# A change to a kernel

A Trainium2 kernel in raw Bass. Each change is traced through the code before it is run; then its result is given, and at the end why.

## The inputs

The reference program's inputs, by name, type and shape:

~~~text
x: float32 [8, 128, 512]
ctx_4096: float32 [8, 128, 512]
L0_attn_w_in: float32 [1284, 512]
L0_attn_conv_w: float32 [768, 4]
L0_attn_conv_b: float32 [768]
L0_attn_A_log: float32 [4]
L0_attn_D: float32 [4]
L0_attn_dt_bias: float32 [4]
L0_attn_w_out: float32 [512, 512]
L0_attn_ln1_w: float32 [512]
L0_attn_ln2_w: float32 [512]
L0_attn_gate_w: float32 [1792, 512]
L0_attn_up_w: float32 [1792, 512]
L0_attn_down_w: float32 [512, 1792]
L0_ffn_W_up: float32 [512, 512]
L0_ffn_gate_w: float32 [4, 512]
L0_ffn_expert_bias: float32 [4]
L0_ffn_lora_A: float32 [4, 8, 512]
L0_ffn_lora_B: float32 [4, 512, 8]
~~~

## The kernel

This version passes the check below. Parts that the changes do not touch are left out, as marked.

~~~python
from contextlib import ExitStack
import concourse.bass as bass
# ... lines 3 to 8 stand in the diff
AX = mybir.AxisListType
LN_EXP = "natural_log_exp_and_others"
P = 128
D = 512
DC = D // P
B = 8
L = 128
TOK = B * L
HALF = TOK // 2
HB = B // 2
H = 4
INTER = 1792
NM = INTER // P
E = 4
RANK = 8
EPS = 1e-5
FUTURE = 1e30
CH = 1024
N_IN = 11
N_CONV = 6
IN_CHUNKS = (N_IN + 1) // 2
# ... lines 30 to 36 stand in the diff
    + tuple((m, hf) for m in range(4, N_IN) for hf in range(2))
CONV_ORDER = tuple((m, hf) for m, hf in IN_ORDER if 1 <= m <= N_CONV)
N_TAPS = 4
DT_LO = 32
N_CONST = 7
# ... lines 42 to 48 stand in the diff
    with es:
        def sb(name, shape, dt=F32):
# ... lines 51 to 69 stand in the diff
        xT = big[:, 8192:9216]
        bT = big[:, 9216:10240]
        dI = big[:, 10240:10752].rearrange("p (h q) -> p h q", h=H)
# ... lines 73 to 78 left out
        hid = big[:, :].rearrange("p (t n) -> p t n", t=B)
        hn = tmp[:, 0:1024].rearrange("p (b n) -> p b n", b=2)
# ... lines 81 to 89 left out
        x2T = tmp[:, 2560:3072]
# ... lines 91 to 121 left out
        bank = [es.enter_context(nc.psum_tensor(f"bank{i}", [P, D], F32)) for i in range(8)]
# ... lines 123 to 125 left out
        raw_in = [sem(f"raw_in{i}") for i in range(RAW)]
# ... lines 127 to 130 left out
        vec_setup = sem("vec_setup")
        idle_ok = sem("idle_ok")
        expa_ok = sem("expa_ok")
# ... lines 134 to 140 stand in the diff
        sp_rest, sp_sum, sp_abs, sp_relu, sp_exp, sp_ln = sem("sp_rest"), sem("sp_sum"), sem("sp_abs"), sem("sp_relu"), sem("sp_exp"), sem("sp_ln")
        dt_ok, a_ok, cs_ok = sem("dt_ok"), sem("a_ok"), sem("cs_ok")
        cv_init, cv_tap, cv_done = sem("cv_init"), sem("cv_tap"), sem("cv_done")
        s1_done, xb_ok, dec_exp = sem("s1_done"), sem("xb_ok"), sem("dec_exp")
        att_ok, attd_ok, y_ps, y_gated = sem("att_ok"), sem("attd_ok"), sem("y_ps"), sem("y_gated")
        y_hi, y_lo = sem("y_hi"), sem("y_lo")
        op_done, h_ok, hx_ok = sem("op_done"), sem("h_ok"), sem("hx_ok")
# ... lines 148 to 153 stand in the diff
            [sem(f"ln{i}_{what}") for i in (1, 2, 3)] for what in ("u", "st", "mv", "log", "rs", "out"))
        q_ps, q_ok, sc_ps, mx_ok, ex_ok = sem("q_ps"), sem("q_ok"), sem("sc_ps"), sem("mx_ok"), sem("ex_ok")
        rinv_ok, exT_ps, exT_ok, pv_ps = sem("rinv_ok"), sem("exT_ps"), sem("exT_ok"), sem("pv_ps")
        x2_ps, x2_ok, x2_hi, x2_lo = sem("x2_ps"), sem("x2_ok"), sem("x2_hi"), sem("x2_lo")
        route_ps, lg_step, z_step, zm_ok = sem("route_ps"), sem("lg_step"), sem("z_step"), sem("zm_ok")
        zmT_ps, zmT_ok, ffn_ps = sem("zmT_ps"), sem("zmT_ok"), sem("ffn_ps")
        block = es.enter_context(nc.Block())
        def tok(b):
# ... lines 162 to 167 stand in the diff
            return ap.rearrange("p (c q) -> p c q", c=DC)
        def context(t):
            return (big[:, bass.ds(t * (NM * P), D)], big[:, bass.ds(t * (NM * P) + D, D)])
        @block.sync
        def _(sp):
            def load_chunk(n):
                sp.dma_start(raw[:, raw_slot(n), :], wstream[n]).then_inc(raw_in[raw_slot(n)], 16)
# ... lines 175 to 186 left out
            load_chunk(2)
            for dst, src in ((dsk[:, :], d_skip.partition_broadcast(P)),
                             (ln2r, ln2_w.partition_broadcast(P)), (ga[:, :, :], gate_lora),
# ... lines 190 to 210 stand in the diff
                    sp.wait_ge(ctx_in[t % 2], 32 * (t // 2))
                keyT, key = context(t)
                sp.dma_start(keyT, ctxT[t]).then_inc(ctx_in[t % 2], 16)
# ... lines 214 to 216 left out
        def _(pool):
# ... lines 218 to 232 left out
            def lo_part(n, dst, hi):
                pool.wait_ge(w_hi, n + 1)
                pool.tensor_tensor(dst, raw[:, raw_slot(n), :], hi.bitcast(F32), ALU.subtract).then_inc(w_lo, 1)
# ... lines 236 to 262 left out
            def residual(b):
                pool.wait_ge(h_ok, b + 1)
                pool.tensor_tensor(rows[:, b, :], rows[:, b, :], acc[:, b % 2, :], ALU.add).then_inc(hx_ok, 1)
# ... lines 266 to 272 stand in the diff
                if b >= 1:
                    residual(b - 1)
# ... lines 275 to 285 stand in the diff
            return IN_ORDER.index(CONV_ORDER[i])
# ... lines 287 to 289 left out
        def three_pass(pe, ps, a_hi, a_lo, b_hi, b_lo, first, last):
            pe.matmul(ps, a_hi, b_lo, start=first, stop=False)
            pe.matmul(ps, a_hi, b_hi, start=False, stop=False)
            return pe.matmul(ps, a_lo, b_hi, start=False, stop=last)
        @block.tensor
        def _(pe):
# ... lines 296 to 365 left out
            def out_proj(b):
# ... lines 367 to 369 left out
                pe.wait_ge(y_lo, b + 1)
                if b >= 2:
# ... lines 372 to 384 stand in the diff
            def gate_up(par, hf, parts=(0, 1)):
                for g in parts:
                    for c in range(DC):
# ... lines 388 to 394 stand in the diff
                for _ in range(count):
                    pe.matmul(bank[bk][:, :], weights, values, start=True, stop=True)
# ... lines 397 to 423 left out
            for b in range(B + 1):
# ... lines 425 to 428 left out
                if b == B - 1:
                    pe.wait_ge(w_lo, LOOP_CHUNK)
                    pe.wait_ge(h2_lo, HB)
                    gate_up(0, 0, (0,))
# ... lines 433 to 468 stand in the diff
                pe.wait_ge(ln_out[0], t + 1)
                for c in range(DC):
                    mm = pe.transpose(bank[2][:, bass.ts(c, P)], u1[:, bass.ts(c, P)], ident[:, :])
                mm.then_inc(q_ps, 1)
            def attend(t, par):
                pe.wait_ge(q_ok, t + 1)
                pe.wait_ge(ctx_in[par], 16 * (t + 2 - par))
                keyT, _ = context(t)
                for c in range(DC):
                    mm = pe.matmul(bank[4][:, 0:P], qT[:, bass.ts(c, P)], blocks(keyT)[:, c, :],
# ... lines 479 to 487 left out
            def turn_x2(t, par):
                pe.wait_ge(ln_out[1], t + 1)
                for c in range(DC):
                    mm = pe.transpose(bank[3][:, bass.ts(c, P)], u2[:, par, bass.ts(c, P)], ident[:, :])
                mm.then_inc(x2_ps, 1)
            def route(t, bk=7):
                pe.wait_ge(x2_ok, t + 1)
                for c in range(DC):
                    mm = pe.matmul(bank[bk][:, 0:E + E * RANK], x2T[:, bass.ts(c, P)], ga[:, c, :],
                                   start=(c == 0), stop=(c == DC - 1))
                mm.then_inc(route_ps, 1)
# ... lines 499 to 511 stand in the diff
                pe.transpose(bank[7][:, P:2 * P], zm, ident[:, :]).then_inc(zmT_ps, 1)
            def lora(t, bk=6):
                pe.wait_ge(zmT_ok, t + 1)
                pe.matmul(bank[bk][:, :], zmT[:, :], lbS[:, :], start=False, stop=True).then_inc(ffn_ps, 1)
            def tail(t, par, d=True, a=True, f=True, first_d=False, first_f=False):
# ... lines 517 to 537 left out
                if d:
# ... lines 539 to 545 stand in the diff
            tail(2, 0, first_f=True)
            with pe.Fori(1, B // 2 - 1) as j:
# ... lines 548 to 568 left out
            route(last - 1)
# ... lines 570 to 576 stand in the diff
            base(last, bk=0)
            turn_z(last)
            lora(last, bk=0)
# ... lines 580 to 587 stand in the diff
                    act.wait_ge(ip_done, last_of_chunk(n - 2) + 1)
                hi_part(n, ringS[:, n % 2, 0, :])
# ... lines 590 to 639 left out
            def decay(b):
# ... lines 641 to 645 left out
                for h in range(H):
                    act.activation(dec[:, b % 2, h, :], bank[b % 2][:, bass.ts(h, L)], ACT.Exp,
# ... lines 648 to 661 stand in the diff
                act.wait_ge(raw_in[raw_slot(0)], 16)
                act.activation(ringS[:, 0, 0, q_], raw[:, raw_slot(0), q_], ACT.Copy).then_inc(w0_hi, 1)
# ... lines 664 to 707 left out
            decay(1)
# ... lines 709 to 721 stand in the diff
                    norm2(b - 1)
                if b == 3:
# ... lines 724 to 757 stand in the diff
                act.activation(hidS[:, par, 0, :], big[:, bass.ds(t * (NM * P), NM * P)], ACT.Copy) \
                    .then_inc(hid_hi, 1)
# ... lines 760 to 783 left out
            def tail(t, par, a=True, f=True, g=True, split=True, first_split=False):
# ... lines 785 to 799 left out
                    copy_z(t - 2)
# ... lines 801 to 808 stand in the diff
# ... lines 809 to 834 left out
        def _(v):
# ... lines 836 to 845 left out
            def low(t, src, hi_ready, done):
                v.wait_ge(hi_ready, t + 1)
                v.tensor_tensor(token_cols(t, 1), blocks(src), token_cols(t, 0).bitcast(F32),
                                ALU.subtract).then_inc(done, 1)
# ... lines 850 to 922 left out
            def gate_y(b):
                v.wait_ge(y_ps, b + 1)
                if b == 0:
# ... lines 926 to 931 stand in the diff
                    v.wait_ge(h2_ps, b - 1)
                v.tensor_tensor(acc[:, b % 2, :], bank[2 + b % 2][:, :], rows[:, b, :], ALU.add).then_inc(h_ok, 1)
            def norm2(b):
                v.wait_ge(rs2, b + 1)
                v.wait_ge(hx_ok, b + 1)
                v.scalar_tensor_tensor(out=acc[:, b % 2, :], in0=acc[:, b % 2, :], scalar=rst[:, 1, b:b + 1],
                                       in1=ln2r, op0=ALU.mult, op1=ALU.mult).then_inc(hn2, 1)
            att(0)
            att(1)
# ... lines 941 to 982 stand in the diff
                                hidS[:, par, 0, :].bitcast(F32), ALU.subtract).then_inc(hid_lo, 1)
# ... lines 984 to 1020 left out
            def add_ffn(t, par, u=u3, bk=6, stored_tiles=None):
                v.wait_ge(ffn_ps, t + 1)
                if stored_tiles is not None:
                    v.wait_ge(stored, 16 * stored_tiles)
# ... lines 1025 to 1034 stand in the diff
            def add_attention(t, par):
# ... lines 1036 to 1041 left out
            def tail(t, par, a=True, f=True, g=True, split=True, first_g=False):
# ... lines 1043 to 1060 left out
                if a:
                    add_attention(t - 1, 1 - par)
                    moments(1, t - 1, u2[:, 1 - par, :])
# ... lines 1064 to 1069 stand in the diff
            tail(4, 0)
            with v.Fori(2, B // 2 - 1) as j:
# ... lines 1072 to 1127 left out
    wstream = np.concatenate([w_in, w_out, ring[0:2], np.stack(loop)])
# ... lines 1129 to 1145 left out
        args.append(nc.dram_tensor(name, a.shape, F32, kind="ExternalInput").ap())
# ... lines 1147 to 1150 left out
~~~

## The check

Each version is built for the chip and then run in the instruction-level simulator with its race detector on. The run must end, and the outputs must be finite and agree with the reference within bounds. A version can fail by a data race, a semaphore race, a deadlock, NaN or inf, wrong values, a read of memory that it has not written, or a refusal by the build. The simulator fills memory that was never written with NaN and refuses most reads of bytes that still belong to an earlier tile. The race detector takes semaphore waits and drains, with what follows from them, as order. Queue order serves between TensorE's matmuls and transposes, except in the row-tile case below; on another engine it does not order a compute instruction's write after an earlier compute instruction's read, whatever the distance. It also counts as data races, when nothing orders them, two engines on one PSUM bank and 32-partition quadrant, reads included; two matmuls from different row tiles of one tiling mode into one bank and quadrant; and two Pool instructions in which different Q7 cores both read or both write the same 16 partitions, the cores being counted from each operand's start partition. A wait on an engine's compute instruction covers its earlier compute instructions. Most reads of SBUF or PSUM bytes last written under another tensor's name are refused, padding included.

## Change 1, to the kernel above

~~~diff
--- before.py
+++ after.py
@@ -3,6 +3,7 @@
 from concourse import mybir
 F32 = mybir.dt.float32
 F32R = mybir.dt.float32r
+U8 = mybir.dt.uint8
 BF16 = mybir.dt.bfloat16
 ALU = mybir.AluOpType
 ACT = mybir.ActivationFunctionType
@@ -30,7 +31,23 @@
 OUT_CHUNK = IN_CHUNKS
 GU_CHUNK = OUT_CHUNK + 2
 LOOP_CHUNK = GU_CHUNK + 2
-RAW = 3
+RAW = 4
+N_GROUP = NM
+G0 = 2
+HALF_K = DC // 2 * P
+B11, B21, B22, T1, T2, T3, T4 = range(7)
+A11, A12, A22, S1, S2, S3, S4 = range(7)
+PRODUCTS = ((A11, B11), (S2, T2), (S1, T1), (S3, T3), (S4, B22), (A22, T4), (A12, B21))
+P1, P6, P5, P7, P3, P4, P2 = range(7)
+WD_SET = tuple(moving for _, moving in PRODUCTS)
+RING = (0, 1, 4, 5, 2, 3, 6, 7)
+GATE_ORDER = (3, 1, 2, 0)
+POOL_WD = (0, 2, 4)
+MOVING_AT = 0
+STATION_AT = MOVING_AT + 7 * 2 * CH
+SIDE_AT = STATION_AT + 7 * CH
+RAW_AT = SIDE_AT + 4 * CH
+ARENA = RAW_AT + RAW * CH
 SEGS = ((0, 8), (8, 10), (10, 12), (12, 14))
 END_SEGS = ((0, 8), (8, 9), (9, 10), (10, 11), (11, 14))
 IN_ORDER = tuple((m, hf) for hf in range(2) for m in range(4)) \
@@ -42,7 +59,15 @@
 def last_of_chunk(n):
     return max(i for i, (m, hf) in enumerate(IN_ORDER) if m // 2 == n)
 def raw_slot(n):
-    return (n - LOOP_CHUNK) % RAW
+    return n % RAW
+def group_load(g):
+    return LOOP_CHUNK - G0 + g
+def wd_load(i):
+    return group_load(N_GROUP) + i
+def base_load(i):
+    return wd_load(NM // 2) + i
+def landed(n):
+    return 16 * (n // RAW + 1)
 def build(nc, x, ctx, ctxT, wstream, conv_w, conv_b, a_log, d_skip, dt_bias, ln1_w, ln2_w,
           gate_lora, expert_bias, lora_b, out):
     es = ExitStack()
@@ -51,19 +76,36 @@
             return es.enter_context(nc.sbuf_tensor(name, shape, dt))
         def sem(name):
             return es.enter_context(nc.semaphore(name))
-        cols_t = sb("cols", [P, 2 * 2 * DC * HALF], F32R)
-        cols = cols_t[:, :].rearrange("p (b s n) -> p b s n", b=2, s=2)
-        colsT = cols_t[:, :].rearrange("p (b s c t) -> p b s c t", b=2, s=2, c=DC)
-        hidS = cols[:, :, :, 0:NM * P]
-        x2S = cols[:, :, :, NM * P:NM * P + 2 * P]
-        wdS_t = sb("wdS", [P, 2 * NM * D], F32R)
-        wdS = wdS_t[:, :].rearrange("p (s n) -> p s n", s=2)
-        ringS_t = sb("ringS", [P, 2 * 2 * CH], F32R)
-        ringS = ringS_t[:, :].rearrange("p (b s n) -> p b s n", b=2, s=2)
+        arena = -(-nc.sbuf_base // 32) * 32
+        sb("arena", [P, 4 * ARENA], U8)
+        def at(name, word, shape, dt=F32):
+            return nc.alloc_sbuf_tensor_at(name, shape, dt, offset=arena + 4 * word)
+        moving_t = at("moving", MOVING_AT, [P, 7 * 2 * CH], F32R)
+        movingS = moving_t[:, :].rearrange("p (m s c n) -> p m s c n", m=7, s=2, c=2)
+        wdS = moving_t[:, :].rearrange("p (m s n) -> p m s n", m=7, s=2)
+        colsT = moving_t[:, 0:2 * 2 * DC * HALF].rearrange("p (b s c t) -> p b s c t", b=2, s=2, c=DC)
+        station_t = at("station", STATION_AT, [P, 2 * 2 * NM * P], F32R)
+        groupS = station_t[:, :].rearrange("p (b s n) -> p b s n", b=2, s=2)
+        hidS = groupS
+        yS = station_t[:, 0:3 * CH].rearrange("p (b s n) -> p b s n", b=3, s=2)
+        ringS = station_t[:, 3 * CH:7 * CH].rearrange("p (b s n) -> p b s n", b=2, s=2)
+        side_t = at("side", SIDE_AT, [P, 4 * CH], F32R)
+        sideS = side_t[:, :].rearrange("p (s n) -> p s n", s=2)
+        side = at("side_f32", SIDE_AT, [P, 4 * CH])
+        raw = at("raw", RAW_AT, [P, RAW, CH])
+        rawS = at("rawS", RAW_AT, [P, RAW * CH], F32R)
+        b12S = rawS[:, 0:2 * CH].rearrange("p (s c n) -> p s c n", s=2, c=2)
+        x2S = rawS[:, CH:2 * CH].rearrange("p (s n) -> p s n", s=2)
         rows = sb("rows", [P, B, D])
         big = sb("big", [P, NM * TOK])
-        raw = sb("raw", [P, RAW, CH])
         tmp = sb("tmp", [P, 7 * D])
+        sums = side[:, 0:CH]
+        sg = tmp[:, 0:4 * D].rearrange("p (k n) -> p k n", k=4)
+        part1 = (tmp[:, 4 * D:5 * D], tmp[:, 5 * D:6 * D])
+        u2u3 = (tmp[:, 6 * D:7 * D], side[:, 4 * D:5 * D])
+        u4 = (side[:, 5 * D:6 * D], side[:, 6 * D:7 * D])
+        c22 = (side[:, 2 * D:3 * D], side[:, 3 * D:4 * D])
+        tf = (tmp[:, 4 * D:6 * D], tmp[:, 4 * D:6 * D], side[:, 2 * D:4 * D], tmp[:, 4 * D:6 * D])
         szT = big[:, 0:4096].rearrange("p (h t) -> p h t", h=H)
         lb = big[0:3 * E * RANK, 0:D]
         cT = big[:, 4096:8192].rearrange("p (h t) -> p h t", h=H)
@@ -134,7 +176,6 @@
         w_hi = sem("w_hi")
         w0_hi, w0_lo, dt_lo = sem("w0_hi"), sem("w0_lo"), sem("dt_lo")
         w_lo = sem("w_lo")
-        ring_lo = sem("ring_lo")
         sq1, lr1, rs1, hn1 = sem("sq1"), sem("lr1"), sem("rs1"), sem("hn1")
         hT_ps, hT_hi, hT_lo = sem("hT_ps"), sem("hT_hi"), sem("hT_lo")
         ip_done, z_done = sem("ip_done"), sem("z_done")
@@ -148,6 +189,15 @@
         sq2, lr2, rs2, hn2 = sem("sq2"), sem("lr2"), sem("rs2"), sem("hn2")
         h2_ps, h2_hi, h2_lo = sem("h2_ps"), sem("h2_hi"), sem("h2_lo")
         gu_done, sg_ok, hid_ok = sem("gu_done"), sem("sg_ok"), sem("hid_ok")
+        t_step, t_diff, t3_ok, t_f32, t_hi, t_lo = sem("t_step"), sem("t_diff"), sem("t3_ok"), sem("t_f32"), sem("t_hi"), sem("t_lo")
+        g_sum, g_hi, g_lo = sem("g_sum"), sem("g_hi"), sem("g_lo")
+        st_done, st_p1, st_u2, st_u4, st_u3 = sem("st_done"), sem("st_p1"), sem("st_u2"), sem("st_u4"), sem("st_u3")
+        st_c22, st_c12, st_c21, st_c11 = sem("st_c22"), sem("st_c12"), sem("st_c21"), sem("st_c11")
+        consumed = (st_p1, st_u2, st_c22, st_u3, st_c12, st_c21, st_c11)
+        gate_ok, up11_ok, up_ok = sem("gate_ok"), sem("up11_ok"), sem("up_ok")
+        wd_hi, wd_lo, wd_lo2 = sem("wd_hi"), sem("wd_lo"), sem("wd_lo2")
+        bw_hi, bw_lo = sem("bw_hi"), sem("bw_lo")
+        hid0_hi, hid0_lo = sem("hid0_hi"), sem("hid0_lo")
         lb_ok = sem("lb_ok")
         hid_hi, hid_lo, down_ps = sem("hid_hi"), sem("hid_lo"), sem("down_ps")
         ln_u, ln_st, ln_mv, ln_log, ln_rs, ln_out = (
@@ -162,6 +212,30 @@
             return bass.ts(b, L)
         def token_cols(t, part):
             return colsT[:, t // HB, part, :, bass.ts(t % HB, P)]
+        def h2_cols(t, part):
+            q = bass.ts(t % HB, P)
+            if t < HB:
+                return (movingS[:, B11:B21 + 1, part, :, q],)
+            return (b12S[:, part, :, q], movingS[:, B22, part, :, q])
+        def h2_src(t, bk):
+            src = bank[bk][:, :].rearrange("p (g c q) -> p g c q", g=2, c=2)
+            return (src,) if t < HB else (src[:, 0, :, :], src[:, 1, :, :])
+        def h2_bank(t):
+            return 4 if t <= HB else t
+        def classic(hf, part, c):
+            if hf == 0:
+                return movingS[:, (B11, B21)[c // 2], part, c % 2, :]
+            return b12S[:, part, c, :] if c < 2 else movingS[:, B22, part, c - 2, :]
+        def t_f32_of(t):
+            return tf[t - HB].rearrange("p (m c q) -> p m c q", m=4, c=2)
+        def t_cols(t, part):
+            return movingS[:, T1:T4 + 1, part, :, bass.ts(t - HB, P)]
+        def hid_block(m, hf):
+            return hid[:, HB * hf:HB * (hf + 1), bass.ts(m, P)]
+        def product_bank(g, n):
+            return bank[RING[(7 * (g - G0) + n) % 8]][:, :]
+        def wd(part, k):
+            return wdS[:, WD_SET[k // 2], part, bass.ts(k % 2, D)]
         def half(hf):
             return bass.ts(hf, HALF)
         def blocks(ap):
@@ -190,21 +264,42 @@
                              *((lb[bass.ts(i, E * RANK), :], lora_b) for i in range(3)),
                              (eb[:, :], expert_bias.partition_broadcast(P))):
                 sp.dma_start(dst, src).then_inc(const_in, 16)
+            load_chunk(3)
             for n in range(RAW, LOOP_CHUNK):
                 sp.wait_ge(w_lo, n - RAW + 1)
                 load_chunk(n)
-            for i in range(RAW):
-                sp.wait_ge(w_lo, LOOP_CHUNK + i - RAW + 1)
-                load_chunk(LOOP_CHUNK + i)
-            with sp.Fori(1, NM // 2) as j:
-                chunks = [sp.snap(3 * j + (LOOP_CHUNK + i)) for i in range(RAW)]
-                for i in range(RAW):
-                    if i == 0:
-                        sp.wait_ge(w_lo, j + LOOP_CHUNK)
-                    else:
-                        sp.wait_ge(ring_lo, 2 * j + (i - 2))
-                    sp.dma_start(raw[:, i, :], wstream[bass.ds(chunks[i], 1)]
-                                 .rearrange("a p n -> (a p) n")).then_inc(raw_in[i], 16)
+            for g in range(G0, N_GROUP):
+                n = group_load(g)
+                if n - RAW < LOOP_CHUNK - 2:
+                    sp.wait_ge(w_lo, n - RAW + 1)
+                elif n - RAW < LOOP_CHUNK:
+                    sp.wait_ge(gu_done, 4)
+                    sp.wait_ge(t3_ok, HB)
+                else:
+                    sp.wait_ge(g_sum, 4 * (g - RAW - G0 + 1))
+                    sp.wait_ge(g_lo, 4 * (g - RAW - G0) + 2)
+                first = LOOP_CHUNK + 3 * (g // 2 - 1) + 1
+                sp.dma_start(raw[:, raw_slot(n), :].rearrange("p (a n) -> p a n", a=2),
+                             wstream[first:first + 2, :, bass.ts(g % 2, D)].rearrange("a p n -> p a n")) \
+                    .then_inc(raw_in[raw_slot(n)], 16)
+            def wait_wd_lo(sp, j):
+                if j in POOL_WD:
+                    sp.wait_ge(wd_lo2, POOL_WD.index(j) + 1)
+                else:
+                    sp.wait_ge(wd_lo, j - sum(i < j for i in POOL_WD) + 1)
+            for j in range(NM // 2):
+                n, g = wd_load(j), N_GROUP - RAW + j
+                if g < N_GROUP:
+                    sp.wait_ge(g_sum, 4 * (g - G0 + 1))
+                    sp.wait_ge(g_lo, 4 * (g - G0) + 2)
+                else:
+                    wait_wd_lo(sp, j - RAW)
+                sp.dma_start(raw[:, raw_slot(n), :], wstream[LOOP_CHUNK + 3 * j]).then_inc(raw_in[raw_slot(n)], 16)
+            for i in range(2):
+                n = base_load(i)
+                wait_wd_lo(sp, NM // 2 - RAW + i)
+                sp.dma_start(raw[:, raw_slot(n), :], wstream[LOOP_CHUNK + 3 * (NM // 2 - 1) + 1 + i]) \
+                    .then_inc(raw_in[raw_slot(n)], 16)
             for t in range(B):
                 sp.wait_ge(hid_lo, t + 1)
                 if t >= 2:
@@ -266,7 +361,7 @@
             skip(0)
             skip(1)
             for i in range(2):
-                lo_part(OUT_CHUNK + i, wdS[:, 1, bass.ts(i, CH)], wdS[:, 0, bass.ts(i, CH)])
+                lo_part(OUT_CHUNK + i, sideS[:, 1, bass.ts(i, CH)], sideS[:, 0, bass.ts(i, CH)])
             for b in range(B + 1):
                 if b + 2 < B:
                     skip(b + 2)
@@ -275,11 +370,63 @@
                 if b == 4:
                     for i in range(2):
                         lo_part(GU_CHUNK + i, ringS[:, i, 1, :], ringS[:, i, 0, :])
+            def t_low(t):
+                pool.wait_ge(t_hi, t - HB + 1)
+                pool.tensor_tensor(t_cols(t, 1), t_f32_of(t), t_cols(t, 0).bitcast(F32), ALU.subtract).then_inc(t_lo, 1)
+            def t3_rest(t):
+                f = t_f32_of(t)[:, 2, :, :]
+                pool.wait_ge(t_diff, t - HB + 1)
+                pool.tensor_tensor(f, f, b12S[:, 1, :, bass.ts(t - HB, P)].bitcast(F32), ALU.subtract).then_inc(t3_ok, 1)
+            def weight_sums(g):
+                i, n = g - G0, group_load(g)
+                m0, m1 = raw[:, raw_slot(n), 0:D], raw[:, raw_slot(n), D:2 * D]
+                a11, a12, a21, a22 = m0[:, 0:HALF_K], m0[:, HALF_K:D], m1[:, 0:HALF_K], m1[:, HALF_K:D]
+                s1, s2, s3, s4 = (sums[:, bass.ts(k, HALF_K)] for k in range(4))
+                pool.wait_ge(raw_in[raw_slot(n)], landed(n))
+                if i == 0:
+                    pool.wait_ge(op_done, B)
+                else:
+                    pool.wait_ge(g_lo, 4 * i)
+                pool.tensor_tensor(s1, a21, a22, ALU.add).then_inc(g_sum, 1)
+                pool.tensor_tensor(s3, a11, a21, ALU.subtract).then_inc(g_sum, 1)
+                pool.wait_ge(g_sum, 4 * i + 1)
+                pool.tensor_tensor(s2, s1, a11, ALU.subtract).then_inc(g_sum, 1)
+                pool.wait_ge(g_sum, 4 * i + 3)
+                pool.tensor_tensor(s4, a12, s2, ALU.subtract).then_inc(g_sum, 1)
+            def up_product(g, k, ready, value):
+                i, j = g - G0, g // 2
+                m, hf = 2 * j + k // 2, k % 2
+                pool.wait_ge(ready, i + 1)
+                pool.wait_ge(gate_ok, 4 * (i // 2) + GATE_ORDER.index(k) + 1)
+                pool.tensor_tensor(hid_block(m, hf), blocks(sg[:, k, :]), blocks(value), ALU.mult).then_inc(up_ok, 1)
+            def wd_low(j):
+                n = wd_load(j)
+                pool.wait_ge(wd_hi, j + 1)
+                pool.tensor_tensor(wdS[:, WD_SET[j], 1, :], raw[:, raw_slot(n), :],
+                                   wdS[:, WD_SET[j], 0, :].bitcast(F32), ALU.subtract).then_inc(wd_lo2, 1)
+            t3_rest(HB)
+            t_low(HB)
+            t3_rest(HB + 1)
+            t_low(HB + 1)
+            weight_sums(G0)
+            t3_rest(HB + 2)
+            t_low(HB + 2)
+            t3_rest(HB + 3)
+            t_low(HB + 3)
+            for g in range(G0, N_GROUP):
+                if g + 1 < N_GROUP:
+                    weight_sums(g + 1)
+                else:
+                    wd_low(POOL_WD[0])
+                if g % 2 == 1:
+                    up_product(g, 3, st_c22, c22[1])
+                    up_product(g, 1, st_c12, u4[1])
+                    if g < N_GROUP - 1:
+                        up_product(g, 2, st_c21, u2u3[1])
+            wd_low(POOL_WD[1])
+            wd_low(POOL_WD[2])
+            pool.wait_ge(st_c21, N_GROUP - G0)
             pool.memset(zm, 0.0).then_inc(zm_clear, 1)
-            with pool.Fori(0, NM // 2) as j:
-                pool.wait_ge(w_hi, 3 * j + (LOOP_CHUNK + 1))
-                pool.tensor_tensor(wdS_t[:, bass.ds(j * CH + NM * D, CH)], raw[:, 0, :],
-                                   wdS_t[:, bass.ds(j * CH, CH)].bitcast(F32), ALU.subtract).then_inc(w_lo, 1)
         N_DVE_IP = 2 + 2 * N_CONV
         IN_BANK = [2 + n % 6 if n <= N_DVE_IP else (7, 2, 3, 4)[(n - N_DVE_IP - 1) % 4] for n in range(2 * N_IN)]
         def conv_product(i):
@@ -372,13 +519,14 @@
                     pe.wait_ge(h_ok, b - 1)
                 for c in range(DC):
                     mm = three_pass(pe, bank[2 + b % 2][:, :],
-                                    token_cols(b, 0)[:, c, :], token_cols(b, 1)[:, c, :],
-                                    wdS[:, 0, bass.ts(c, D)], wdS[:, 1, bass.ts(c, D)], c == 0, c == DC - 1)
+                                    yS[:, b % 3, 0, bass.ts(c, P)], yS[:, b % 3, 1, bass.ts(c, P)],
+                                    sideS[:, 0, bass.ts(c, D)], sideS[:, 1, bass.ts(c, D)], c == 0, c == DC - 1)
                 mm.then_inc(op_done, 1)
-            def turn_h2(b, bk):
+            def turn_h2(b):
+                bk = h2_bank(b)
                 pe.wait_ge(hn2, b + 1)
                 if b >= 1:
-                    pe.wait_ge(h2_lo, b if bk == 4 else B - 2)
+                    pe.wait_ge(h2_lo, min(b, HB + 1))
                 for c in range(DC):
                     mm = pe.transpose(bank[bk][:, bass.ts(c, P)], acc[:, b % 2, bass.ts(c, P)], ident[:, :])
                 mm.then_inc(h2_ps, 1)
@@ -388,7 +536,7 @@
                         col = g * D + c * P
                         mm = three_pass(pe, bank[4 * par + 2 * hf + g][:, :],
                                         ringS[:, par, 0, col:col + P], ringS[:, par, 1, col:col + P],
-                                        colsT[:, hf, 0, c, :], colsT[:, hf, 1, c, :], c == 0, c == DC - 1)
+                                        classic(hf, 0, c), classic(hf, 1, c), c == 0, c == DC - 1)
                 if g == 1:
                     mm.then_inc(gu_done, 1)
             def keep_warm(count, bk, weights, values):
@@ -433,36 +581,66 @@
                 if b == B:
                     gate_up(0, 0, (1,))
                 if b >= 3:
-                    turn_h2(b - 3, 4)
+                    turn_h2(b - 3)
                 if b >= 1:
                     out_proj(b - 1)
                 if b < 3:
                     scores_of(b + 2)
+            def strassen(g):
+                i, buf = g - G0, g % 2
+                for n, (a, m) in enumerate(PRODUCTS):
+                    q = 7 * i + n
+                    if n == 0:
+                        pe.wait_ge(g_lo, 4 * i + 2)
+                    if n == 1:
+                        pe.wait_ge(g_lo, 4 * i + 4)
+                        if i == 0:
+                            pe.wait_ge(t_lo, HB)
+                    if q < 8:
+                        pe.wait_ge(hid_ok, q // 2 + 1)
+                    else:
+                        pe.wait_ge(consumed[(q - 8) % 7], (q - 8) // 7 + 1)
+                    for c in range(2):
+                        w = bass.ds(a * HALF_K + c * P, P)
+                        mm = three_pass(pe, product_bank(g, n), groupS[:, buf, 0, w], groupS[:, buf, 1, w],
+                                        movingS[:, m, 0, c, :], movingS[:, m, 1, c, :], c == 0, c == 1)
+                    mm.then_inc(st_done, 1)
             pe.wait_ge(h2_lo, B - 2)
+            pe.wait_ge(t_step, 3)
             gate_up(1, 0, (0,))
-            turn_h2(B - 2, 6)
-            turn_h2(B - 1, 7)
+            turn_h2(B - 2)
+            turn_h2(B - 1)
+            pe.wait_ge(t_step, 7)
             gate_up(1, 0, (1,))
             pe.wait_ge(h2_lo, B)
             gate_up(0, 1)
+            pe.wait_ge(t_step, 15)
             gate_up(1, 1)
-            with pe.Fori(1, NM // 2) as j:
-                for hf in range(2):
-                    for par in range(2):
-                        if hf == 0:
-                            pe.wait_ge(ring_lo, 2 * j + (par - 1))
-                        pe.wait_ge(hid_ok, 4 * j + (2 * hf + par - 3))
-                        gate_up(par, hf)
+            for g in range(G0, N_GROUP):
+                strassen(g)
             def down(t, par, seg, first_use, segs=SEGS):
                 k0, k1 = segs[seg]
+                first_tile = first_use and par == 0
                 if k0 == 0:
-                    pe.wait_ge(hid_lo, t + 1)
+                    if first_use:
+                        q = 7 * (N_GROUP - G0) // 8 * 8 + RING.index(par) - 8 * (RING.index(par) >= 7 * (N_GROUP - G0) % 8)
+                        pe.wait_ge(consumed[q % 7], q // 7 + 1)
+                    if first_tile:
+                        pe.wait_ge(hid0_lo, 1)
+                    else:
+                        pe.wait_ge(hid_lo, t + 1)
                     if not first_use:
                         pe.wait_ge(ln_u[0], t - 1)
                 for k in range(k0, k1):
+                    if first_tile and k % 2 == 0:
+                        if k // 2 in POOL_WD:
+                            pe.wait_ge(wd_lo2, POOL_WD.index(k // 2) + 1)
+                        else:
+                            pe.wait_ge(wd_lo, k // 2 - sum(i < k // 2 for i in POOL_WD) + 1)
+                    if first_tile and k == NM - 2:
+                        pe.wait_ge(hid_lo, 1)
                     mm = three_pass(pe, bank[par][:, :], hidS[:, par, 0, bass.ts(k, P)],
-                                    hidS[:, par, 1, bass.ts(k, P)], wdS[:, 0, bass.ts(k, D)],
-                                    wdS[:, 1, bass.ts(k, D)], k == 0, k == NM - 1)
+                                    hidS[:, par, 1, bass.ts(k, P)], wd(0, k), wd(1, k), k == 0, k == NM - 1)
                 if k1 == NM:
                     mm.then_inc(down_ps, 1)
             def turn_x1(t):
@@ -499,13 +677,12 @@
             def base(t, first_use=False, bk=6):
                 pe.wait_ge(x2_lo, t + 1)
                 if first_use:
-                    pe.wait_ge(ring_lo, NM)
+                    pe.wait_ge(bw_lo, 2)
                 elif bk == 6:
                     pe.wait_ge(ln_u[2], t)
                 for c in range(DC):
-                    b_, q = c // 2, bass.ts(c % 2, P)
-                    three_pass(pe, bank[bk][:, :], x2S[:, b_, 0, q], x2S[:, b_, 1, q],
-                               ringS[:, c // 2, 0, bass.ts(c % 2, D)], ringS[:, c // 2, 1, bass.ts(c % 2, D)],
+                    q, k = bass.ts(c, P), bass.ts(c, D)
+                    three_pass(pe, bank[bk][:, :], x2S[:, 0, q], x2S[:, 1, q], sideS[:, 0, k], sideS[:, 1, k],
                                c == 0, False)
             def turn_z(t):
                 pe.wait_ge(zm_ok, t + 1)
@@ -539,7 +716,6 @@
                     down(t, par, 3, first_d)
                 if f:
                     lora(t - 2)
-            pe.wait_ge(w_lo, LOOP_CHUNK + NM // 2)
             pe.wait_ge(lb_ok, 2)
             tail(0, 0, a=False, f=False, first_d=True)
             tail(1, 1, f=False, first_d=True)
@@ -570,7 +746,7 @@
             mix(last)
             base(last - 1)
             turn_x2(last, 1)
-            keep_warm(4, 2, wdS[:, 0, 0:P], wdS[:, 0, 0:D])
+            keep_warm(4, 2, wd(0, 0)[:, 0:P], wd(0, 0))
             turn_z(last - 1)
             route(last, bk=1)
             lora(last - 1)
@@ -580,8 +756,7 @@
         @block.scalar
         def _(act):
             def hi_part(n, dst):
-                landed = sum(raw_slot(i) == raw_slot(n) for i in range(n + 1))
-                act.wait_ge(raw_in[raw_slot(n)], 16 * landed)
+                act.wait_ge(raw_in[raw_slot(n)], landed(n))
                 act.activation(dst, raw[:, raw_slot(n), :], ACT.Copy).then_inc(w_hi, 1)
             def ring_hi(n):
                 if n >= 2:
@@ -648,14 +823,20 @@
                                    bias=xb[:, b % 2, P + h:P + h + 1], scale=-1.0).then_inc(dec_exp, 1)
             def hi_of_y(b):
                 act.wait_ge(y_gated, b + 1)
-                act.activation(token_cols(b, 0), blocks(hn[:, b % 2, :]), ACT.Copy).then_inc(y_hi, 1)
+                act.activation(yS[:, b % 3, 0, :], hn[:, b % 2, :], ACT.Copy).then_inc(y_hi, 1)
             def norm2(b):
                 act.wait_ge(h_ok, b + 1)
                 squares(1, b, acc[:, b % 2, :], sq2)
                 rms(1, b, b + 1, sq2, lr2, rs2)
-            def hi_of_h2(b, bk):
+            def hi_of_h2(b):
                 act.wait_ge(h2_ps, b + 1)
-                act.activation(token_cols(b, 0), blocks(bank[bk][:, :]), ACT.Copy).then_inc(h2_hi, 1)
+                for dst, src in zip(h2_cols(b, 0), h2_src(b, h2_bank(b))):
+                    done = act.activation(dst, src, ACT.Copy)
+                done.then_inc(h2_hi, 1)
+            def hi_of_t(t):
+                act.wait_ge(t_f32, t - HB + 1)
+                act.wait_ge(t3_ok, t - HB + 1)
+                act.activation(t_cols(t, 0), t_f32_of(t), ACT.Copy).then_inc(t_hi, 1)
             act.preload_act_table_set(LN_EXP)
             def first_hi(q):
                 q_ = bass.ts(q, D)
@@ -709,13 +890,13 @@
             for i in range(4, 2 * H):
                 z_silu(i)
                 if i in (4, 5):
-                    hi_part(OUT_CHUNK + i - 4, wdS[:, 0, bass.ts(i - 4, CH)])
+                    hi_part(OUT_CHUNK + i - 4, sideS[:, 0, bass.ts(i - 4, CH)])
             act.preload_act_table_set(LN_EXP)
             for b in range(B + 1):
                 if b < B:
                     hi_of_y(b)
                 if b >= 3:
-                    hi_of_h2(b - 3, 4)
+                    hi_of_h2(b - 3)
                 if b + 2 < B:
                     decay(b + 2)
                 if b >= 1:
@@ -724,34 +905,90 @@
                     for i in range(2):
                         act.wait_ge(ip_done, 2 * N_IN)
                         hi_part(GU_CHUNK + i, ringS[:, i, 0, :])
-            hi_of_h2(B - 2, 6)
-            hi_of_h2(B - 1, 7)
-            def sg(v, par, hf, first_use):
+            hi_of_h2(B - 2)
+            hi_of_t(HB)
+            hi_of_h2(B - 1)
+            hi_of_t(HB + 1)
+            def sg_classic(v, par, hf):
                 act.wait_ge(gu_done, v + 1)
-                if not first_use:
+                if v >= 2:
                     act.wait_ge(hid_ok, v - 1)
                 act.activation(hn[:, par, :], bank[4 * par + 2 * hf][:, :], ACT.Silu).then_inc(sg_ok, 1)
-            landed = [sum(raw_slot(n) == i for n in range(LOOP_CHUNK)) for i in range(RAW)]
-            def loop_hi(j, i, dst):
-                act.wait_ge(raw_in[i], 16 * j + 16 * (landed[i] + 1))
-                act.activation(dst, raw[:, i, :], ACT.Copy).then_inc(w_hi, 1)
-            def pair(j, first_use, last=False):
-                sg(4 * j, 0, 0, first_use)
-                sg(4 * j + 1, 1, 0, first_use)
-                loop_hi(j, 0, wdS_t[:, bass.ds(j * CH, CH)])
-                if last:
-                    act.wait_ge(hid_ok, 2 * NM - 2)
-                    act.activation(hidS[:, 0, 0, :], big[:, 0:NM * P], ACT.Copy).then_inc(hid_hi, 1)
-                sg(4 * j + 2, 0, 1, False)
-                loop_hi(j, 1, ringS[:, 0, 0, :])
-                sg(4 * j + 3, 1, 1, False)
-            pair(0, True)
-            loop_hi(0, 2, ringS[:, 1, 0, :])
-            with act.Fori(1, NM // 2 - 1) as j:
-                pair(j, False)
-                loop_hi(j, 2, ringS[:, 1, 0, :])
-            pair(NM // 2 - 1, False, last=True)
-            loop_hi(NM // 2 - 1, 2, ringS[:, 1, 0, :])
+            def weight_hi(g):
+                i, n, buf = g - G0, group_load(g), g % 2
+                act.wait_ge(raw_in[raw_slot(n)], landed(n))
+                if i == 0:
+                    act.wait_ge(op_done, B)
+                elif i == 1:
+                    act.wait_ge(gu_done, 4)
+                else:
+                    act.wait_ge(st_done, 7 * (i - 1))
+                act.activation(groupS[:, buf, 0, 0:D], raw[:, raw_slot(n), 0:D], ACT.Copy).then_inc(g_hi, 1)
+                act.activation(groupS[:, buf, 0, D:D + HALF_K], raw[:, raw_slot(n), D + HALF_K:2 * D], ACT.Copy) \
+                    .then_inc(g_hi, 1)
+            def sums_hi(g):
+                i, buf = g - G0, g % 2
+                act.wait_ge(g_sum, 4 * (i + 1))
+                act.activation(groupS[:, buf, 0, D + HALF_K:7 * HALF_K], sums, ACT.Copy).then_inc(g_hi, 1)
+            def copy_p1(g):
+                i, buf = g - G0, g % 2
+                act.wait_ge(st_done, 7 * i + P1 + 1)
+                if i < 2:
+                    act.wait_ge(t_lo, HB)
+                elif buf == 1:
+                    act.wait_ge(up11_ok, i // 2)
+                act.activation(part1[buf], product_bank(g, P1), ACT.Copy).then_inc(st_p1, 1)
+            def gate_silu(g, k, ready, value):
+                i = g - G0
+                act.wait_ge(ready, i + 1)
+                if k == GATE_ORDER[0]:
+                    if i >= 2:
+                        act.wait_ge(up_ok, 3 * (i // 2))
+                        act.wait_ge(up11_ok, i // 2)
+                    else:
+                        act.wait_ge(hid_ok, 4)
+                act.activation(sg[:, k, :], value, ACT.Silu).then_inc(gate_ok, 1)
+            def wd_high(j):
+                n = wd_load(j)
+                act.wait_ge(raw_in[raw_slot(n)], landed(n))
+                act.wait_ge(st_done, 7 * (N_GROUP - 1 - G0) + j + 1)
+                act.activation(wdS[:, WD_SET[j], 0, :], raw[:, raw_slot(n), :], ACT.Copy).then_inc(wd_hi, 1)
+            def bw_high(i):
+                n = base_load(i)
+                act.wait_ge(raw_in[raw_slot(n)], landed(n))
+                act.activation(sideS[:, 0, bass.ts(i, CH)], raw[:, raw_slot(n), :], ACT.Copy).then_inc(bw_hi, 1)
+            sg_classic(0, 0, 0)
+            weight_hi(G0)
+            hi_of_t(HB + 2)
+            sg_classic(1, 1, 0)
+            hi_of_t(HB + 3)
+            sums_hi(G0)
+            sg_classic(2, 0, 1)
+            sg_classic(3, 1, 1)
+            for g in range(G0, N_GROUP):
+                i, buf = g - G0, g % 2
+                last = g == N_GROUP - 1
+                if not last:
+                    weight_hi(g + 1)
+                copy_p1(g)
+                if not last:
+                    sums_hi(g + 1)
+                else:
+                    wd_high(0)
+                    act.wait_ge(st_done, 7 * i)
+                    act.wait_ge(up_ok, 3 * (i // 2))
+                    act.wait_ge(up11_ok, i // 2)
+                    act.activation(hidS[:, 0, 0, 0:(NM - 2) * P], big[:, 0:(NM - 2) * P], ACT.Copy).then_inc(hid0_hi, 1)
+                    for j in range(1, NM // 2 - 1):
+                        wd_high(j)
+                if buf == 0:
+                    gate_silu(g, 3, st_c22, c22[0])
+                    gate_silu(g, 1, st_c12, u4[0])
+                    gate_silu(g, 2, st_c21, u2u3[0])
+                    gate_silu(g, 0, st_c11, part1[0])
+            act.wait_ge(up11_ok, NM // 2 - 1)
+            act.activation(hidS[:, 0, 0, (NM - 2) * P:NM * P], big[:, (NM - 2) * P:NM * P], ACT.Copy).then_inc(hid_hi, 1)
+            wd_high(NM // 2 - 1)
             def split_hid(t, par, first_use=False):
                 if not first_use:
                     act.wait_ge(down_ps, t - 1)
@@ -801,8 +1038,10 @@
                 if a:
                     rstd(1, t - 1)
             act.preload_act_table_set(LN_EXP)
-            act.wait_ge(hid_ok, 2 * NM)
+            act.wait_ge(up_ok, 3 * (NM // 2 - 1) - 1)
             tail(0, 0, a=False, f=False, g=False, first_split=True)
+            bw_high(0)
+            bw_high(1)
             tail(1, 1, f=False, g=False)
             tail(2, 0, g=False)
             with act.Fori(1, B // 2 - 1) as j:
@@ -926,6 +1165,39 @@
                     v.wait_ge(z_done, 2 * H)
                 v.tensor_tensor(blocks(hn[:, b % 2, :]), blocks(bank[7][:, :]), szT[:, :, tok(b)], ALU.mult) \
                     .then_inc(y_gated, 1)
+            def low_y(b):
+                v.wait_ge(y_hi, b + 1)
+                v.tensor_tensor(yS[:, b % 3, 1, :], hn[:, b % 2, :], yS[:, b % 3, 0, :].bitcast(F32), ALU.subtract) \
+                    .then_inc(y_lo, 1)
+            def low_h2(b):
+                v.wait_ge(h2_hi, b + 1)
+                for hi, lo, src in zip(h2_cols(b, 0), h2_cols(b, 1), h2_src(b, h2_bank(b))):
+                    done = v.tensor_tensor(lo, src, hi.bitcast(F32), ALU.subtract)
+                done.then_inc(h2_lo, 1)
+            def token_sums(t):
+                i, q = t - HB, bass.ts(t - HB, P)
+                b12, b22 = h2_src(t, h2_bank(t))
+                f = t_f32_of(t)
+                b11 = [movingS[:, B11, part, :, q].bitcast(F32) for part in range(2)]
+                b21 = [movingS[:, B21, part, :, q].bitcast(F32) for part in range(2)]
+                if i == 0:
+                    v.wait_ge(h2_ps, t + 1)
+                    v.wait_ge(dec_exp, H * B)
+                if i in (1, 3):
+                    v.wait_ge(t_lo, (1, None, 2)[i - 1])
+                if i == 2:
+                    v.wait_ge(op_done, B)
+                v.tensor_tensor(f[:, 0, :, :], b12, b11[0], ALU.subtract).then_inc(t_step, 1)
+                v.wait_ge(h2_lo, t + 1)
+                v.tensor_tensor(f[:, 2, :, :], b22, b12S[:, 0, :, q].bitcast(F32), ALU.subtract).then_inc(t_diff, 1)
+                v.wait_ge(t_step, 4 * i + 1)
+                v.tensor_tensor(f[:, 0, :, :], f[:, 0, :, :], b11[1], ALU.subtract).then_inc(t_step, 1)
+                v.wait_ge(t_step, 4 * i + 2)
+                v.tensor_tensor(f[:, 1, :, :], b22, f[:, 0, :, :], ALU.subtract).then_inc(t_step, 1)
+                v.wait_ge(t_step, 4 * i + 3)
+                v.tensor_tensor(f[:, 3, :, :], f[:, 1, :, :], b21[0], ALU.subtract).then_inc(t_step, 1)
+                v.wait_ge(t_step, 4 * i + 4)
+                v.tensor_tensor(f[:, 3, :, :], f[:, 3, :, :], b21[1], ALU.subtract).then_inc(t_f32, 1)
             def add_h(b):
                 v.wait_ge(op_done, b + 1)
                 if b >= 2:
@@ -941,42 +1213,107 @@
             for b in range(B + 1):
                 if b < B:
                     gate_y(b)
-                    low(b, hn[:, b % 2, :], y_hi, y_lo)
+                    low_y(b)
                 if b >= 3:
-                    low(b - 3, bank[4][:, :], h2_hi, h2_lo)
+                    low_h2(b - 3)
                 if b >= 2:
                     norm2(b - 2)
                 if b + 2 < B:
                     att(b + 2)
                 if b >= 1:
                     add_h(b - 1)
+            token_sums(HB)
             norm2(B - 1)
-            low(B - 2, bank[6][:, :], h2_hi, h2_lo)
-            low(B - 1, bank[7][:, :], h2_hi, h2_lo)
+            low_h2(B - 2)
+            token_sums(HB + 1)
+            low_h2(B - 1)
             def hidden(n, m, par, hf):
-                dst = hid[:, HB * hf:HB * (hf + 1), bass.ds(m * P, P)]
                 v.wait_ge(sg_ok, n + 1)
-                v.tensor_tensor(dst, blocks(hn[:, par, :]), blocks(bank[4 * par + 2 * hf + 1][:, :]), ALU.mult) \
-                    .then_inc(hid_ok, 1)
-            def ring_low(j, par):
-                v.wait_ge(w_hi, 3 * j + (LOOP_CHUNK + par + 2))
-                v.tensor_tensor(ringS[:, par, 1, :], raw[:, par + 1, :], ringS[:, par, 0, :].bitcast(F32),
-                                ALU.subtract).then_inc(ring_lo, 1)
-            def pair(j, last=False):
-                hidden(4 * j, 2 * j, 0, 0)
-                hidden(4 * j + 1, 2 * j + 1, 1, 0)
+                v.tensor_tensor(hid_block(m, hf), blocks(hn[:, par, :]), blocks(bank[4 * par + 2 * hf + 1][:, :]),
+                                ALU.mult).then_inc(hid_ok, 1)
+            def weight_lo(g):
+                i, n, buf = g - G0, group_load(g), g % 2
+                for k, (lo, hi) in enumerate(((0, D), (D, D + HALF_K))):
+                    src = raw[:, raw_slot(n), 0:D] if k == 0 else raw[:, raw_slot(n), D + HALF_K:2 * D]
+                    v.wait_ge(g_hi, 3 * i + k + 1)
+                    v.tensor_tensor(groupS[:, buf, 1, lo:hi], src, groupS[:, buf, 0, lo:hi].bitcast(F32), ALU.subtract) \
+                        .then_inc(g_lo, 1)
+            def sums_lo(g, k):
+                i, buf = g - G0, g % 2
+                q = bass.ds(D + HALF_K + k * D, D)
+                v.wait_ge(g_hi, 3 * (i + 1))
+                if i == 0 and k == 1:
+                    v.wait_ge(gu_done, 3)
+                v.tensor_tensor(groupS[:, buf, 1, q], sums[:, bass.ts(k, D)], groupS[:, buf, 0, q].bitcast(F32),
+                                ALU.subtract).then_inc(g_lo, 1)
+            def combine(g, n, dst, other, done, op=ALU.add):
+                v.wait_ge(st_done, 7 * (g - G0) + n + 1)
+                v.tensor_tensor(dst, other, product_bank(g, n), op).then_inc(done, 1)
+            def up_first(g):
+                v.wait_ge(gate_ok, 4 * ((g - G0) // 2 + 1))
+                v.wait_ge(st_c11, g - G0 + 1)
+                v.tensor_tensor(hid_block(2 * (g // 2), 0), blocks(sg[:, 0, :]), blocks(part1[1]), ALU.mult)                     .then_inc(up11_ok, 1)
+            def wd_low(j):
+                n = wd_load(j)
+                v.wait_ge(wd_hi, j + 1)
+                v.tensor_tensor(wdS[:, WD_SET[j], 1, :], raw[:, raw_slot(n), :],
+                                wdS[:, WD_SET[j], 0, :].bitcast(F32), ALU.subtract).then_inc(wd_lo, 1)
+            def bw_low(i):
+                n = base_load(i)
+                v.wait_ge(bw_hi, i + 1)
+                v.tensor_tensor(sideS[:, 1, bass.ts(i, CH)], raw[:, raw_slot(n), :],
+                                sideS[:, 0, bass.ts(i, CH)].bitcast(F32), ALU.subtract).then_inc(bw_lo, 1)
+            hidden(0, 0, 0, 0)
+            token_sums(HB + 2)
+            weight_lo(G0)
+            hidden(1, 1, 1, 0)
+            token_sums(HB + 3)
+            sums_lo(G0, 0)
+            hidden(2, 0, 0, 1)
+            sums_lo(G0, 1)
+            hidden(3, 1, 1, 1)
+            for g in range(G0, N_GROUP):
+                i, buf = g - G0, g % 2
+                last = g == N_GROUP - 1
+                if not last:
+                    weight_lo(g + 1)
+                if i >= 2:
+                    if buf == 0:
+                        v.wait_ge(gate_ok, 4 * (i // 2))
+                    else:
+                        v.wait_ge(up_ok, 3 * (i // 2))
+                v.wait_ge(st_p1, i + 1)
+                combine(g, P6, u2u3[buf], part1[buf], st_u2)
+                v.wait_ge(st_u2, i + 1)
+                combine(g, P5, u4[buf], u2u3[buf], st_u4)
+                if not last:
+                    sums_lo(g + 1, 0)
+                else:
+                    v.wait_ge(hid0_hi, 1)
+                    v.tensor_tensor(hidS[:, 0, 1, 0:(NM - 2) * P], big[:, 0:(NM - 2) * P],
+                                    hidS[:, 0, 0, 0:(NM - 2) * P].bitcast(F32), ALU.subtract).then_inc(hid0_lo, 1)
+                combine(g, P7, u2u3[buf], u2u3[buf], st_u3)
+                v.wait_ge(st_u3, i + 1)
+                combine(g, P5, c22[buf], u2u3[buf], st_c22)
+                v.wait_ge(st_u4, i + 1)
+                combine(g, P3, u4[buf], u4[buf], st_c12)
+                if not last:
+                    sums_lo(g + 1, 1)
+                else:
+                    wd_low(1)
+                combine(g, P4, u2u3[buf], u2u3[buf], st_c21, ALU.subtract)
+                combine(g, P2, part1[buf], part1[buf], st_c11)
                 if last:
-                    v.wait_ge(hid_hi, 1)
-                    v.tensor_tensor(hidS[:, 0, 1, :], big[:, 0:NM * P], hidS[:, 0, 0, :].bitcast(F32),
-                                    ALU.subtract).then_inc(hid_lo, 1)
-                hidden(4 * j + 2, 2 * j, 0, 1)
-                ring_low(j, 0)
-                hidden(4 * j + 3, 2 * j + 1, 1, 1)
-            with v.Fori(0, NM // 2 - 1) as j:
-                pair(j)
-                ring_low(j, 1)
-            pair(NM // 2 - 1, last=True)
-            ring_low(NM // 2 - 1, 1)
+                    v.wait_ge(st_c21, i + 1)
+                    v.tensor_tensor(hid_block(NM - 1, 0), blocks(sg[:, 2, :]), blocks(u2u3[1]), ALU.mult)
+                if buf == 1:
+                    up_first(g)
+            v.wait_ge(hid_hi, 1)
+            v.tensor_tensor(hidS[:, 0, 1, (NM - 2) * P:NM * P], big[:, (NM - 2) * P:NM * P],
+                            hidS[:, 0, 0, (NM - 2) * P:NM * P].bitcast(F32), ALU.subtract).then_inc(hid_lo, 1)
+            for j in range(3, NM // 2):
+                if j not in POOL_WD:
+                    wd_low(j)
             def split_hid(t, par):
                 v.wait_ge(hid_hi, t + 1)
                 v.tensor_tensor(hidS[:, par, 1, :], big[:, bass.ds(t * (NM * P), NM * P)],
@@ -1025,10 +1362,9 @@
                 v.tensor_tensor(u, bank[bk][:, :], u2[:, par, :], ALU.add).then_inc(ln_u[2], 1)
             def split_x2(t):
                 v.wait_ge(x2_ok, t + 1)
-                src = x2T.rearrange("p (b n) -> p b n", b=2)
-                v.tensor_copy(x2S[:, :, 0, :], src).then_inc(x2_hi, 1)
+                v.tensor_copy(x2S[:, 0, :], x2T).then_inc(x2_hi, 1)
                 v.wait_ge(x2_hi, t + 1)
-                v.tensor_tensor(x2S[:, :, 1, :], src, x2S[:, :, 0, :].bitcast(F32), ALU.subtract).then_inc(x2_lo, 1)
+                v.tensor_tensor(x2S[:, 1, :], x2T, x2S[:, 0, :].bitcast(F32), ALU.subtract).then_inc(x2_lo, 1)
             def row_max(t):
                 v.wait_ge(sc_ps, t + 1)
                 v.tensor_reduce(sm[:, 0:1], bank[4][:, 0:P], AX.X, ALU.max, negate=True).then_inc(mx_ok, 1)
@@ -1064,6 +1400,8 @@
                     normed(1, t - 1, u2[:, 1 - par, :])
             v.wait_ge(zm_clear, 1)
             tail(0, 0, a=False, f=False, g=False)
+            bw_low(0)
+            bw_low(1)
             tail(1, 1, f=False, g=False)
             tail(2, 0, g=False)
             tail(3, 1, first_g=True)
~~~

### Trace

1. Hunks in order.
 - Constants: RAW 3→4, Strassen indices, slot arithmetic.
 - Memory: one `arena` with aliased `moving`, `station`, `side`/`sideS`, `raw`/`rawS`; new `tmp` views `sg`, `part1`, and `u2u3`, `tf` with views in `tmp` and `side`.
 - Semaphores: `ring_lo` goes; `t_*`, `g_*`, `st_*`, `wd_*`, `bw_*` and `hid0_*` come.
 - Helpers for h2 columns, banks and weights.
 - SP: group, down-weight and base-weight loads.
 - Pool: `t3_rest`, `t_low`, `weight_sums`, `up_product`, `wd_low`.
 - PE: y from `yS`, h2 banks 4 to 7, `strassen`, new waits in `down`, `base`.
 - ScalarE: high parts, `copy_p1`, `gate_silu`, `wd_high`.
 - VectorE: `token_sums`, `weight_lo`, `sums_lo`, the `combine` chain, `wd_low`, `bw_low`.
 - Tail: `x2S` reshaped, base weights converted after `tail(0)`.

2. Is the algebra right? T1=B12-B11, T2=B22-T1, T3=B22-B12, T4=T2-B21; S1=a21+a22, S2=S1-a11, S3=a11-a21, S4=a12-S2. The outputs are P1+P2, U4+P3, U3-P4 and U3+P5. That is the Winograd form. `GATE_ORDER` and `hid_block(2*j + k // 2, k % 2)` put k=3 on the odd m and second half. Values close.

3. Raw slots. LOOP_CHUNK=10, so group 2 is load 10 (slot 2), group 13 is load 21, down weights are 22 to 28 and base is 29, 30. Load 10 waits `w_lo` 7 (chunk 6, slot 2). Loads 12 and 13 replace `b12S` in slots 0, 1 after `gu_done` 4 and `t3_ok` 4. Load 14 waits `g_sum` 4 and `g_lo` 2, which cover group 2. Load 22 waits `g_sum` 36 and `g_lo` 34, group 10's values. Load 26 waits `wd_lo2` 1, load 30 waits `wd_lo2` 3. All name the slot's last user.

4. Is `b12S` written while chunks 8, 9 are still read? PE has `pe.wait_ge(w_lo, LOOP_CHUNK)` at b=7 before `turn_h2(4)`, and ScalarE writes only after `h2_ps` 5. The order holds.

5. `station` overlap. Group buffer 0 is words 0 to 3583; `ringS` begins at 3072. The only early piece that enters `ringS` is `sums_lo(G0, 1)`, words 3072 to 3583, after `gu_done` 3, the last use of par 0. Buffer 1 waits `gu_done` 4. Later groups wait `st_done` 7*(i-1). Closed.

6. PSUM at the handover. Bank 4 holds tile 4 until its third step; `pe.wait_ge(t_step, 3)` guards it, 7 guards bank 5, 15 guards banks 6 and 7. In Strassen, q=0..7 use banks 0,1,4,5,2,3,6,7 with `hid_ok` 1,1,2,2,3,3,4,4, matching the classic pairs. From q=8, `consumed[(q - 8) % 7]` names the last reader of product q-8; P5's is `st_c22`. For `down`, q is 80 for bank 0 and 81 for bank 1, with counts 12. Closed.

7. Does the startup lock? `token_sums(5)` waits `t_lo` 1; pool needs `t_hi` 1, ScalarE needs `t_f32` 1 and `t3_ok` 1, all from tile 4. `gu_done` 4 needs `t_step` 15, which VectorE reaches after `hidden(1)`, needing only `gu_done` 2. At the end `hid0_hi` needs `st_done` 77, `up_ok` 15, `up11_ok` 5, all from groups through 12. Pool's total is 17, matching `3 * (NM // 2 - 1) - 1`. No cycle appears.

8. `part1[0]` is rewritten by `copy_p1(4)` after ScalarE's own read in `gate_silu(2, 0, ...)`. Is the write ordered? `weight_hi(4)` follows that read; VectorE waits `g_hi` 8, raises `g_lo` to 10, PE waits that before q=14, and ScalarE waits `st_done` 15. The loop through three engines closes it.

9. The in-place chain within one group on VectorE, i=0, buf=0:
 - P6: `combine(g, P6, u2u3[buf], part1[buf], st_u2)` writes U2, then `v.wait_ge(st_u2, i + 1)`.
 - P5: `combine(g, P5, u4[buf], u2u3[buf], st_u4)` reads U2.
 - `sums_lo(g + 1, 0)` waits `g_hi` 6.
 - P7: `combine(g, P7, u2u3[buf], u2u3[buf], st_u3)` overwrites U2 after `st_done` 4.
 The P5 instruction reads the 512 words that P7 writes. What orders them? `v.wait_ge(st_u4, i + 1)` stands only later, before P3. Queue order does not serve for a write after an earlier read on VectorE.

10. Could another wait carry the order? `st_done` 4 is product q=3, whose waits are `hid_ok` 2 and earlier `g_lo`, `t_lo`. `g_hi` 6 is `sums_hi(3)`: it follows `copy_p1(2)` and `g_sum` 8; pool's `weight_sums(3)` waits `g_lo` 4, raised before this group's chain. None depends on the P5 instruction. Middle trip i=6: `st_done` 46 is q=45, which waits `consumed[2]`, `st_c22` at 6, group index 5. `g_hi` 24 leads back to `g_lo` 28, raised in the previous iteration. Last trip i=11: the intervening wait is `hid0_hi` 1, which needs nothing of group 13 beyond its first product, `st_done` 78. Every group leaves the pair unordered.

11. A second such pair: `combine(g, P5, c22[buf], u2u3[buf], st_c22)` reads U3, and `combine(g, P4, u2u3[buf], ...)` overwrites it. Between stand `st_u4`, `st_done` for P3 and P4, and `g_hi` 3*(i+2) of `sums_lo`, already met. `st_u4` was raised before the U3 read, so it does not cover it. PE's P4 at q=7i+5 waits group i-1's counts once i reaches 1. No wait on the current `st_c22` stands between them. By contrast `part1` in P2 is safe, since `st_u2` covers P6's read.

12. Tail. The last `hid_block(NM - 1, 0)` reads `sg[:, 2, :]`; `st_p1` 12 follows the gates of group 12 on ScalarE. `bw_high` overwrites `c22` after `up_ok` 17. Base load 29 and `x2S` share slot 1; first use of `x2S` follows `bw_low(0)` through `ln_out[1]`, as far as the printed calls show. The mixer's other `tmp` views are left out.

13. Weighing: slot, bank and count arithmetic agree throughout. The unordered rewrite of `u2u3` after the `u4` read is present in the first Strassen group and on every schedule, because no chain through another engine reaches it. The values would probably be right, as the queue is in order, but the race detector does not accept that order. The forecast is a data race at the P7 combine.

Verdict before the run: it fails with a data race (chance of passing: 13 in 100).

### Result

The version passed the check. It also gave the right result on a Trainium2 chip.

## Why change 1 passed

A near version deadlocked:

~~~text
DeadlockException: Deadlock detected!
simulate(): machine quiescent with 45 timeline(s) still parked — deadlock:
  core 0 I-147: parked on SemWait { wait: SyncWait { sync_type: semaphore, id: 194, ant_name: Some("wd_lo"), wait_mode: sem_ge_imm, wait_value: Some(2), wait_reg: None }, receive_overhead_ns: 0 }
  core 0 I-1875: parked on SemWait { wait: SyncWait { sync_type: semaphore, id: 194, ant_name: Some("wd_lo"), wait_mode: sem_ge_imm, wait_value: Some(2), wait_reg: None }, receive_overhead_ns: 29 }
~~~

From that version to this one:

~~~diff
--- before.py
+++ after.py
@@ -987,5 +987,5 @@
                     gate_silu(g, 2, st_c21, u2u3[0])
                     gate_silu(g, 0, st_c11, part1[0])
-            act.wait_ge(up11_ok, N_GROUP // 2)
+            act.wait_ge(up11_ok, NM // 2 - 1)
             act.activation(hidS[:, 0, 0, (NM - 2) * P:NM * P], big[:, (NM - 2) * P:NM * P], ACT.Copy).then_inc(hid_hi, 1)
             wd_high(NM // 2 - 1)
~~~

The place that could most easily have broken is the hand-off of the last two blocks of `hid`. `up_first(g)` runs only for odd `g` from 3 to 13, so it raises `up11_ok` six times. ScalarE waits `up11_ok` for `NM // 2 - 1`, which is 6, and then raises `hid_hi`.

The near version waited for `N_GROUP // 2`, which is 7, since `N_GROUP = NM = 14`. Groups 0 and 1 go the classic way and never raise `up11_ok`. ScalarE therefore stops before `hid_hi`, and VectorE stops at `v.wait_ge(hid_hi, 1)`, ahead of `wd_low(3)`. Only `wd_low(1)` has raised `wd_lo`, so it stays at 1.

Two places wait for `wd_lo` 2: PE in `down` at k=6, and SP before `base_load(0)` through `wait_wd_lo(sp, 3)`. They are likely the two parked instructions, which the message does not assign to engines. The rule comes from the code and the message: a wait above the final count never ends.

The pass also shows that the detector accepted the rewrites of `u2u3`. No printed wait that orders them was found, so why it accepted them is not settled. The VectorE page does not settle it either: it describes a pipeline flush after each op, but adds that a next op that is not held starts earlier. The chip's right result shows only that the values came out right in that run.

The trace in hindsight. Steps 9 to 11 made the forecast. Their counts recount correctly: `st_done` 4 and 46, `g_hi` 6 and 24, `st_c22` 6. The leap was from finding no chain to a report by the detector: step 10 already ends with "Every group leaves the pair unordered", step 11 says the same of the U3 pair, and step 13 makes it a race "on every schedule". The run reported no race, for this pair or for the U3 pair of step 11, so the passing version has neither as a detected fault. Nothing found in the printed code shows why, and the given rule on queue order points the other way. The certainty about the detector was too high; step 13's remark that the values would probably be right held in the simulator and on the chip.

Step 7 ended with "No cycle appears" after testing `hid0_hi`, `up_ok` and `up11_ok` 5. It never visited `act.wait_ge(up11_ok, NM // 2 - 1)`, the wait on which the near version died. Counting `up_first` over odd `g` from 3 to 13 gives 6 and closes it before any run. The totals that step 7 does give, 17 for `up_ok` and 5 for `up11_ok` before the last group, are right.

To carry over. Where a change peels the first groups off a loop, count the increments that each semaphore still gets and compare the total with every final wait on it. Failing to find an ordering chain for an in-place rewrite on VectorE whose instruction itself reads the same words it overwrites, such as P7's and P4's of `u2u3`, should lower confidence, not settle a race.
